# A change to a kernel

A Trainium2 kernel in raw Bass. Each change is traced through the code before it is run; then its result is given, and at the end why.

## The inputs

From the reference program:

~~~python
kernel_name = 'mk_macaron_d1_jaxref_r8_72c62c'
~~~

The reference program's inputs, by name, type and shape:

~~~text
L0_attn_x: float32 [4, 512, 256]
L0_attn_wq_codes: float32 [256, 2048]
L0_attn_wq_scales: float32 [8, 2048]
L0_attn_bq: float32 [2048]
L0_attn_wk_codes: float32 [256, 2048]
L0_attn_wk_scales: float32 [8, 2048]
L0_attn_bk: float32 [2048]
L0_attn_wv_codes: float32 [256, 2048]
L0_attn_wv_scales: float32 [8, 2048]
L0_attn_bv: float32 [2048]
L0_attn_wo_codes: float32 [2048, 256]
L0_attn_wo_scales: float32 [64, 256]
L0_attn_bo: float32 [256]
L0_ffn_router_w: float32 [16, 256]
L0_ffn_gate_w: float32 [16, 256, 128]
L0_ffn_up_w: float32 [16, 256, 128]
L0_ffn_down_w: float32 [16, 128, 256]
L0_ffn_shared_gate_w: float32 [256, 256]
L0_ffn_shared_up_w: float32 [256, 256]
L0_ffn_shared_down_w: float32 [256, 256]
~~~

## The kernel

This version passes the check below. Parts that the changes do not touch are left out, as marked.

~~~python
from contextlib import ExitStack
import concourse.bass as bass
from concourse import mybir
P = 128
F32 = mybir.dt.float32
F32R = mybir.dt.float32r
BF16 = mybir.dt.bfloat16
F16 = mybir.dt.float16
I32 = mybir.dt.int32
U32 = mybir.dt.uint32
ALU = mybir.AluOpType
ACT = mybir.ActivationFunctionType
# ... lines 13 to 16 left out
B, S, D = 4, 512, 256
NTOK = B * S
NT = NTOK // P
KT = D // P
H, HD = 16, 128
QB = S // P
NE, TOPK, FE, FS = 16, 2, 128, 256
HG = 4
NG = H // HG
UNITS = B * H
# ... lines 27 to 29 left out
P_SCALE = 2.0 ** 15
# ... lines 31 to 57 left out
GROUPS = (1, 3) + 5 * (4,)
FIRST_RUN = 4
assert ((QB - 1) * S * TOPK - NE * (P - 1)) / P > 2 * FIRST_RUN - 1
# ... lines 61 to 66 stand in the diff
O_SH = O_XT + 2 * KT * NTOK
# ... lines 68 to 73 stand in the diff
O_RAW = O_PM + QB * S
WORK = O_RAW + 3 * CH
def wait(eng, sem, value):
    if value > 0:
        eng.wait_ge(sem, value)
class Carver:
    def __init__(self, tensor, start=0):
        self.t, self.at = tensor, start
    def cut(self, words):
        a = self.t[:, self.at:self.at + words]
        self.at += words
        return a
class Steps:
    def __init__(self, eng, sem):
        self.eng, self.sem, self.n = eng, sem, 0
    def did(self, ins):
        ins.then_inc(self.sem, 1)
# ... lines 91 to 93 left out
    def link(self, ins):
        self.did(ins)
        self.settle()
class Views:
    pass
SEMAPHORES = (
    "cst_in rw_in rw tri b_in bo_in bo bias w_hi w_lo e_in dv av pool_steps "
    "pre_in pre_mul pre_out "
    "rstd0 rstda rstd1 ve0 vea ve1 lnact xn_act0 xn_acta xn_act1 xn_dve0 xn_dvea xn_dve1 xn_pool1 "
    "xt0 xta xt1 xt_hi0 xt_hia xt_hi1 xt_lo0 xt_loa xt_lo1 "
    "lg0 lg1 lg_sb rk_sb l_read0 l_read1 hot0 hot1 e2 rank0 rank1 cnt pos0 pos1 posp "
    "tt row behind need there blank fill0 gpos empty fill1 scat0 scat_3 toff0 toff1 "
# ... lines 106 to 112 stand in the diff
        def sb(name, shape, dt=F32):
            return ctx.enter_context(nc.sbuf_tensor(name, shape, dt))
        m = Views()
# ... lines 116 to 122 stand in the diff
        work = sb("work", [P, WORK])
        cst = sb("cst", [P, C_N])
        m.cst = cst
        m.ident = cst[:, C_ID:C_ID + P]
        m.iota = cst[:, C_IOTA:C_IOTA + NE]
        m.tri = sb("tri", [P, P], BF16)
        m.one = sb("one", [P, P], BF16)
        m.stats = sb("stats", [P, QB, 6])
        m.mv = sb("mv", [P, NT, 2])
        m.ln = sb("ln", [P, 2, 4, QB])
# ... lines 133 to 137 left out
        m.top = sb("top", [P, QB, 8])
        m.idx = sb("idx", [P, QB, 8], U32)
        m.dl = sb("dl", [P, 3, NT])
        m.wt = sb("wt", [P, TOPK, NT])
        m.pos = sb("pos", [P, TOPK, NT], I32)
        tab = sb("tab", [P, 2 * SEG + 2 + NE + QB])
        runs = sb("runs", [P, QB * NE + 4 * SEG])
        m.tt = sb("tt", [P, 4])
        m.gpos = sb("gpos", [P, TOPK, NT], I32)
        m.fill = sb("fill", [P, 1], I32)
        m.toff = sb("toff", [1, NPAIR], I32)
        m.words = sb("words", [1, WORDS], I32)
        m.need = sb("need", [1, B * RESULTS], I32)
        m.bias = sb("bias", [P, 3, H])
        soft = sb("soft", [P, 3, QB])
        m.mx, m.sm, m.ri = (soft[:, i, :] for i in range(3))
        m.bank = [ctx.enter_context(nc.psum_tensor(f"bank{i}", [P, 512], F32)) for i in range(8)]
# ... lines 155 to 160 stand in the diff
        m.any_rows = [R[:, at:at + NT * D].bitcast(F32) for at in (O_XT, O_Z)]
        m.Wsh = R[:, O_SH:O_Z].rearrange("p (l n) -> p l n", l=2)
        m.sh_words = R[:, O_SH:O_Z].bitcast(F32)
        m.We = R[:, O_Z:O_SMALL].rearrange("p (e l n) -> p e l n", e=NE, l=2)
        c = Carver(R, O_SMALL)
        m.hT = c.cut(2 * 2 * S).rearrange("p (j l n) -> p j l n", j=2, l=2)
# ... lines 167 to 179 stand in the diff
        m.rows = Yw.rearrange("p (t d) -> p t d", t=NT)
        m.sg_later = m.rows[:, NT - 4:NT, :].rearrange("p (j i) d -> p j i d", j=2)
        m.yb = Yw[:, 0:TOPK * QB * D].rearrange("p (b k t d) -> p b k t d", b=1, k=TOPK, t=QB)
        m.yx = R[:, O_Z:O_Z + TOPK * QB * D].bitcast(F32).rearrange("p (k t d) -> p k t d", k=TOPK, t=QB)
# ... lines 184 to 188 left out
        m.planes = Pw.bitcast(F16).rearrange("p (q l n) -> p q l n", q=QB, l=2)
        m.tri_one = Pw[:, 0:2 * P]
        m.rwT = Pw[:, 2 * P:2 * P + KT * NE].rearrange("p (k e) -> p k e", k=KT)
        c = Carver(runs)
        m.count = c.cut(QB * NE).rearrange("p (q e) -> p q e", q=QB)
        m.upto = c.cut(SEG).bitcast(I32).rearrange("p (r e) -> p r e", r=RUNS)
# ... lines 195 to 200 stand in the diff
        m.dnb = c.cut(RESULTS * 2 * D).rearrange("p (b n) -> p b n", b=RESULTS)
        m.hr = c.cut(4 * P).rearrange("p (b j n) -> p b j n", b=2, j=2)
        Rw = work[:, O_RAW:WORK]
        m.stg = [Rw[:, i * CH:(i + 1) * CH] for i in range(3)] + [Pw[:, 0:CH]]
        c = Carver(Rw, 3 * CH - 3 * QB * NE)
        m.lg_sb = c.cut(2 * QB * NE)
# ... lines 207 to 212 stand in the diff
            return s[name]
        for name in SEMAPHORES:
            sem(name)
# ... lines 216 to 219 left out
        m.y_first = [sem(f"y_first{i}") for i in range(B)]
        m.y_in = [sem(f"y_in{i}") for i in range(B)]
        m.raw_in = [sem(f"raw_in{i}") for i in range(4)]
        m.flipped = [sem(f"flip{h}") for h in range(2)]
# ... lines 224 to 263 left out
LANDING = {(0, 0): 0, (0, 2): 2, (0, 3): 3, (1, 0): 0, (1, 1): 1}
def landing(m, f, b, k, i):
    if (f, b) in LANDING:
        q, half = LANDING[f, b], i % 2
        at = q * S + half * D
# ... lines 269 to 284 left out
END = {2: ("Ta", 1, 1), 3: ("V", 5), 4: ("V", 7), 6: ("Ta", 2, 1), 7: ("V", 9), 8: ("V", 11),
# ... lines 286 to 291 left out
STATS = {0: ("a", 1), 4: ("a", 2), 8: ("a", 3), 54: ("1", 0), 58: ("1", 1)}
STATS_END = {61: ("1", 2)}
CHOOSE = {57: 0, 61: 1}
CHOSEN = {59: 0, 62: 1}
RSTD = {u + 1: x for u, x in list(STATS.items()) + list(STATS_END.items())}
def weight_work():
    work = {1: [("o", 0, 0)], 2: [("o", 0, 1)], 3: [("o", 0, 2)], 4: [("o", 0, 3)]}
    for g in range(1, NG):
        first = 16 * g
        for hh in range(HG):
            at = 4 + hh // 2 if g == 1 else first - 8 + hh // 2
            work.setdefault(at, []).append(("v", g, hh))
        for hh in range(HG):
            work.setdefault(first - HG + hh, []).extend([("q", g, hh), ("k", g, hh)])
        for hh in range(HG):
            work.setdefault(first + max(0, hh - 1), []).append(("o", g, hh))
    return work
WEIGHTS_AT = weight_work()
FETCH_LAST = {1: (0, 1, 2), 2: (3, 4, 5), 3: (6, 7)}
BIAS_O = {18: (0,), 19: (1, 2), 20: (3,)}
# ... lines 312 to 324 stand in the diff
                     .rearrange("(p t) d -> p t d", p=P)).then_inc(m.x_in[q], 16)
    def chunk(c):
        wait(sp, s["w_lo"], c - STAGES + 1)
# ... lines 328 to 331 left out
    sp.dma_start(m.rwT[:], t["router"].rearrange("p (k e) -> p k e", k=KT)).then_inc(s["rw_in"], 16)
# ... lines 333 to 338 left out
    sp.dma_start(m.bias[:], t["attn_bias"].rearrange("p (a h) -> p a h", a=3)).then_inc(s["b_in"], 16)
    sp.dma_start(m.xs_dram[0][SPARE:XROWS, :], t["empty"][:, 0:D]).then_inc(s["empty"], 16)
    def empty_spare():
        sp.dma_start(m.xs_dram[1][SPARE:XROWS, :], t["empty"][:, 0:D]).then_inc(s["empty"], 16)
# ... lines 343 to 349 stand in the diff
    def store(f, p):
        sp.wait_ge(s["r_ev"], NPAIR * f + p + 1)
# ... lines 352 to 355 left out
    def part(n):
        b = n % 4
        wait(sp, s["wprep"], n - 3)
        sp.dma_start(m.raw[:, :, b, :], t["parts"][n].rearrange("p (c n) -> p c n", c=2)).then_inc(m.raw_in[b], 16)
# ... lines 360 to 386 left out
    def presplit(e):
        wait(sp, s["pre_mul"], 2 * (e - 1))
        sp.dma_start(m.pre_raw[:, e % 2, :], t["ffn_w"][:, W_SH + e * W_EX:W_SH + (e + 1) * W_EX])\
            .then_inc(s["pre_in"], 16)
    def presplit_out(e):
        sp.wait_ge(s["pre_mul"], 2 * (e + 1))
        sp.dma_start(m.w_dram[e], m.pre_w.rearrange("p l n -> p (l n)")).then_inc(s["pre_out"], 16)
# ... lines 394 to 399 left out
    sp.dma_start(m.sh_dram, m.sh_words).then_inc(s["sh_out"], 16)
    for n in range(4, 3 * HG):
        part(n)
    def expert(e):
        sp.dma_start(m.We[:, e].bitcast(F32).rearrange("p l n -> p (l n)"), m.w_dram[e]).then_inc(s["e_in"], 16)
    sp.wait_ge(s["dn"], 2 * QB)
    sp.wait_ge(s["sh_out"], 16)
    for u in range(UNITS):
# ... lines 408 to 411 left out
        for kind, g, hh in WEIGHTS_AT.get(u + 1, ()):
            part(part_of(kind, g, hh))
        if u == 11:
            sp.wait_ge(s["comb0"], B)
            sp.wait_ge(s["xta"], KT * B)
            sp.dma_start(m.bo, t["bo"].broadcast_to([P, D])).then_inc(s["bo_in"], 16)
        if u + 1 in PRESPLIT:
# ... lines 419 to 454 stand in the diff
        for h in range(2):
            sp.wait_ge(s["comb1"], 2 * b + h + 1)
# ... lines 457 to 460 left out
    sp.wait_ge(s["out"], 2 * 16 * B)
def pool_program(nc, pool, m, s):
# ... lines 463 to 476 left out
    def stored(f, b):
# ... lines 478 to 484 left out
        pool.wait_ge(s["gpos"], TOPK * B * f + TOPK * (b + 1))
# ... lines 486 to 493 left out
    pool.wait_ge(s["xt_hi0"], KT * QB)
# ... lines 495 to 497 left out
    st = Steps(pool, s["pool_steps"])
    pool.wait_ge(s["b_in"], 16)
    nc.gpsimd.tensor_scalar(m.bias[:, 0, :], m.bias[:, 0, :], SM_SCALE, None, ALU.mult).then_inc(s["bias"], 1)
    nc.gpsimd.tensor_scalar(m.bias[:, 2, :], m.bias[:, 2, :], P_SCALE, None, ALU.mult).then_inc(s["bias"], 1)
    values = [("v", 0, i) for i in range(HG)]
    others = [(a, 0, i) for i in range(HG) for a in "qk"]
    def scaled(kind, g, hh):
        n = part_of(kind, g, hh)
        pool.wait_ge(m.raw_in[n % 4], 16 * (n // 4 + 1))
        codes, scales = m.raw[:, 0, n % 4, :], m.raw[:, 1, n % 4, :]
# ... lines 508 to 516 stand in the diff
        else:
            hi, lo = (m.Wh[:, hh, "qko".index(kind), l, :] for l in range(2))
            src = codes
            if g > 0:
                pool.wait_ge(s["y" if kind == "o" else kind], 16 * g - 3 + hh)
        st.link(nc.gpsimd.tensor_copy(hi, src))
        nc.gpsimd.tensor_tensor(lo, src, hi.bitcast(F32), ALU.subtract).then_inc(s["wprep"], 1)
# ... lines 524 to 537 stand in the diff
        src = m.pre_raw[:, e % 2, :]
        hi, lo = (m.pre_w[:, l, :].bitcast(F32R) for l in range(2))
        nc.gpsimd.tensor_copy(hi, src).then_inc(s["pre_mul"], 1)
        pool.wait_ge(s["pre_mul"], 2 * e + 1)
        nc.gpsimd.tensor_tensor(lo, src, m.pre_w[:, 0, :], ALU.subtract).then_inc(s["pre_mul"], 1)
    pool.wait_ge(s["blank"], 16 * BLANKS)
    stored(0, 0)
    pool.wait_ge(s["gu"], 2)
    for j in range(TOPK * QB):
        pool.wait_ge(s["r_ev"], SLOW_FROM + j)
# ... lines 548 to 553 stand in the diff
    pool.wait_ge(s["r_xt"], MOST)
    for j in range(TOPK * QB):
        fetch(0, 1, j)
        if j < HG - 1:
            halved(*values[j + 1])
        else:
            weights(*others[j - HG + 1])
# ... lines 561 to 566 left out
    def normalize(q):
        pool.wait_ge(s["rstd1"], q + 1)
        for i in range(QB * q, QB * q + QB):
            nc.gpsimd.tensor_scalar(m.rows[:, i, :], m.X[:, i, :], m.mv[:, i, 0:1], m.rstd[:, 0, i:i + 1],
                                    ALU.subtract, ALU.mult).then_inc(s["xn_pool1"], 1)
        pool.wait_ge(s["xn_pool1"], QB * (q + 1))
    rank = m.rk_sb.rearrange("p (t e) -> p t e", e=NE).unsqueeze(1).broadcast_to([P, TOPK, QB, NE])
    def positions(q):
        g, hot = nc.gpsimd, m.hot[:, q % 2]
        pool.wait_ge(s["rk_sb"], q + 1)
        st.link(g.tensor_tensor(hot, hot, rank, ALU.mult))
        for n in (8, 4, 2, 1):
            st.link(g.tensor_tensor(hot[:, :, :, 0:n], hot[:, :, :, 0:n], hot[:, :, :, n:2 * n], ALU.add))
# ... lines 580 to 583 left out
            out=m.xs_dram[1], out_offset=bass.IndirectOffsetOnAxis(ap=m.pos[:, k, n:n + 1], axis=0),
            in_=rows_of(q)[:, i, :], in_offset=None).then_inc(s["scat0" if q < QB - 1 else "scat_3"], 16)
    def scatters(q, js):
# ... lines 587 to 595 stand in the diff
        for j in FETCH_LAST.get(t, ()):
            fetch(0, 3, j)
        for b in BIAS_O.get(t, ()):
            if b == 0:
                pool.wait_ge(s["bo_in"], 16)
            pool.wait_ge(s["y_add"], B)
            xb = m.X[:, QB * b:QB * b + QB, :]
            nc.gpsimd.tensor_tensor(xb, xb, m.bo.unsqueeze(1).broadcast_to([P, QB, D]), ALU.add).then_inc(s["bo"], 1)
        if t in PRESPLIT:
            presplit(PRESPLIT[t])
        if t == 55:
            pool.wait_ge(s["pre_out"], 16 * NE)
            pool.wait_ge(s["bo"], B)
# ... lines 609 to 658 left out
def act_program(nc, act, t, m, s):
    X, bank = m.X, m.bank
    lnact = [0]
    def rstd(ph, q):
        ln = m.ln[:, q % 2]
        act.wait_ge(s[f"ve{ph}"], q + 1 - (ph == "a"))
# ... lines 665 to 669 left out
    def normalize(ph, q, dst, tiles):
        act.wait_ge(s[f"rstd{ph}"], q + 1)
        for i in tiles:
            nc.scalar.activation(dst[:, i, :], X[:, QB * q + i, :], ACT.Identity,
                                 bias=m.rstd[:, 1, QB * q + i:QB * q + i + 1],
                                 scale=m.rstd[:, 0, QB * q + i:QB * q + i + 1]).then_inc(s[f"xn_act{ph}"], 1)
    def xt_hi(ph, q, kt, bk):
        act.wait_ge(s[f"xt{ph}"], KT * q + kt + 1)
        if ph == "a" and q in (2, 3):
            act.wait_ge(s["comb0"], q + 1)
        nc.scalar.activation(m.xT[:, 0, kt, q * S:(q + 1) * S], bank[bk][:], ACT.Copy).then_inc(s[f"xt_hi{ph}"], 1)
# ... lines 681 to 686 left out
    def shared(f, k):
        act.wait_ge(s["gu"], 2 * QB * f + k + 1)
        wait(act, s["h_lo"], 2 * QB * f + k - 1)
        nc.scalar.activation(shared_place(m, f, k), halves(bank[gate_bank(f, k)][:]), ACT.Silu).then_inc(s["silu"], 1)
    def shared_hi(f, k):
# ... lines 692 to 695 left out
        else:
            wait(act, s["dn"], 2 * QB * f + 2 * (k // 2))
        nc.scalar.activation(halves(turned_h(m, f, k // 2)[:, k % 2, 0, :]), shared_place(m, f, k), ACT.Copy).then_inc(s["h_hi"], 1)
    def tiles(f):
        for p in range(-1, NPAIR + 2):
            if p + 1 < NPAIR:
                b = (p + 1) % 2
                act.wait_ge(s["r_xt"], NPAIR * f + p + 2)
                wait(act, s["r_gu"], NPAIR * f + p)
# ... lines 705 to 709 left out
            if 0 <= p < NPAIR:
                b = p % 2
                act.wait_ge(s["r_gu"], NPAIR * f + p + 1)
                wait(act, s["r_ht"], NPAIR * f + p - 1)
# ... lines 714 to 717 left out
            if 0 <= p - 1 < NPAIR:
                b = (p - 1) % 2
                act.wait_ge(s["r_ht"], NPAIR * f + p)
                wait(act, s["r_dn"], NPAIR * f + p - 2)
                nc.scalar.activation(m.hrT[:, b, 0, :], bank[4 + b][:, 0:2 * P], ACT.Copy)\
                    .then_inc(s["r_hhi"], 1)
            if 0 <= p - 2:
                b = (p - 2) % RESULTS
                act.wait_ge(s["r_dn"], NPAIR * f + p - 1)
                wait(act, m.put[b], PUT_F * f + 16 * ((p - 2) // RESULTS))
# ... lines 728 to 781 left out
    def v_hi(n, bk=0):
        act.wait_ge(s["v"], n + 1)
        wait(act, s["o"], 4 * (n // 4) - 4)
        nc.scalar.activation(m.V[:, n // 4 % 2, 0, n % 4, :], bank[bk][:], ACT.Copy).then_inc(s["v_hi"], 1)
    def qk_hi(bk, dst, name, u, which):
        h = HG * group_of(u) + u % HG
        act.wait_ge(s[name], u + 1)
        wait(act, s["s"], 4 * u)
        nc.scalar.activation(dst[:, 0, :], bank[bk][:], ACT.Identity, bias=m.bias[:, which, h:h + 1],
                             scale=1.0).then_inc(s[f"{name}_hi"], 1)
    def exp_(u, qb):
        act.wait_ge(s["max"], 4 * u + (qb + 1))
        wait(act, s["rsum"], 2 * (u - 1) + qb // 2 + 1)
        nc.scalar.activation(s_bank(m, qb)[:], s_bank(m, qb)[:], ACT.Exp, bias=m.mx[:, qb:qb + 1], scale=1.0,
                             accum_out=m.sm[:, qb:qb + 1]).then_inc(s["exp"], 1)
    def scaled(u, half):
        done = 4 * u + 2 * half + 2
        pair = slice(2 * half, 2 * half + 2)
        act.wait_ge(s["exp"], done)
        nc.scalar.activation(m.sm[:, pair], m.sm[:, pair], ACT.Copy, scale=1.0 / P_SCALE).then_inc(s["sums"], 1)
    def p_a(u, qb):
        act.wait_ge(s["rsum"], 2 * u + qb // 2 + 1)
        wait(act, m.flipped[qb // 2], 16 * u)
        nc.scalar.activation(m.planes[:, qb, 0, :], s_bank(m, qb)[:], ACT.Copy, scale=m.ri[:, qb:qb + 1])\
            .then_inc(s["p_a"], 1)
    def o_hi(u):
        h = HG * group_of(u) + u % HG
        act.wait_ge(s["o"], u + 1)
        wait(act, s["y"], u)
        nc.scalar.activation(m.oT[:, 0, :], bank[1][:], ACT.Identity, bias=m.bias[:, 2, h:h + 1],
                             scale=1.0).then_inc(s["o_hi"], 1)
    def extra(event, bk):
# ... lines 814 to 816 left out
        elif kind in ("Ta", "T1"):
            xt_hi(kind[1], *at, bk)
        elif kind == "L1":
            act.wait_ge(s["lg1"], at[0] + 1)
            wait(act, s["l_read1"], at[0])
            nc.scalar.activation(m.lg_sb, bank[bk][:, 0:2 * QB * NE], ACT.Copy).then_inc(s["lg_sb"], 1)
        else:
            act.wait_ge(s["rank1"], at[0] + 1)
            wait(act, s["posp"], at[0])
            nc.scalar.activation(m.rk_sb, bank[bk][:, 0:QB * NE], ACT.Copy).then_inc(s["rk_sb"], 1)
    act.wait_ge(s["bias"], 2)
# ... lines 828 to 845 left out
    for u in range(1, PERIODS):
        turned = u - 1 in END and END[u - 1][0] in ("Ta", "T1")
# ... lines 848 to 893 left out
def dve_program(nc, dve, m, s):
    X, bank = m.X, m.bank
    v_ = nc.vector
    st = Steps(dve, s["dv"])
# ... lines 898 to 909 left out
    def variance(ph, q):
        v_.tensor_scalar(m.ln[:, q % 2, 0, :], m.mv[:, QB * q:QB * q + QB, 1], LN_EPS, None, ALU.add)\
            .then_inc(s[f"ve{ph}"], 1)
    lnact = [0]
    def rstd(ph, q):
# ... lines 915 to 918 left out
        dve.wait_ge(s[f"ve{ph}"], q + 1 - (ph == "a"))
        st.link(v_.scalar_tensor_tensor(out=a, in0=ve, scalar=-0.5, in1=r0, op0=ALU.mult, op1=ALU.mult))
        st.link(v_.tensor_tensor(b, a, r0, ALU.mult))
        st.link(v_.scalar_tensor_tensor(out=m.rstd[:, 0, tiles], in0=b, scalar=1.5, in1=r0, op0=ALU.add, op1=ALU.mult))
        v_.scalar_tensor_tensor(out=m.rstd[:, 1, tiles], in0=m.mv[:, tiles, 0], scalar=-1.0,
                                in1=m.rstd[:, 0, tiles], op0=ALU.mult, op1=ALU.mult).then_inc(s[f"rstd{ph}"], 1)
    def rstd_step(u, step):
        if u not in RSTD:
            return
        ph, q = RSTD[u]
# ... lines 929 to 940 left out
        else:
            st.settle()
            v_.scalar_tensor_tensor(out=m.rstd[:, 1, tiles], in0=m.mv[:, tiles, 0], scalar=-1.0,
                                    in1=m.rstd[:, 0, tiles], op0=ALU.mult, op1=ALU.mult).then_inc(s[f"rstd{ph}"], 1)
    def root(ph, q):
# ... lines 946 to 954 left out
        v_.scalar_tensor_tensor(out=m.rstd[:, 1, tiles], in0=m.mv[:, tiles, 0], scalar=-1.0,
                                in1=m.rstd[:, 0, tiles], op0=ALU.mult, op1=ALU.mult).then_inc(s[f"rstd{ph}"], 1)
    def normalize(ph, q, dst, tiles):
        for i in tiles:
            n = QB * q + i
            v_.tensor_scalar(dst[:, i, :], X[:, n, :], m.mv[:, n, 0:1], m.rstd[:, 0, n:n + 1],
                             ALU.subtract, ALU.mult).then_inc(s[f"xn_dve{ph}"], 1)
    def xt_lo(ph, q, kt, bk):
        dve.wait_ge(s[f"xt_hi{ph}"], KT * q + kt + 1)
        part = m.xT[:, :, kt, q * S:(q + 1) * S]
        v_.tensor_tensor(part[:, 1], bank[bk][:], part[:, 0].bitcast(F32), ALU.subtract)\
            .then_inc(s[f"xt_lo{ph}"], 1)
    split = iter(range(NCHUNK))
    def split_lo(count):
        for _, c in zip(range(count), split):
            hi, lo = chunk_place(m, c)
            dve.wait_ge(s["w_hi"], c + 1)
            v_.tensor_tensor(lo, m.stg[c % STAGES], hi.bitcast(F32), ALU.subtract).then_inc(s["w_lo"], 1)
# ... lines 973 to 1007 left out
    base = c1[:, C_S:C_S + NE]
# ... lines 1009 to 1017 left out
        st.link(v_.scalar_tensor_tensor(out=m.own, in0=m.iota, scalar=c1[:, C_FILL:C_FILL + 1],
                                        in1=count[:, QB - 1, :], op0=ALU.is_equal, op1=ALU.mult))
# ... lines 1020 to 1023 left out
        at = ahead
        st.link(v_.tensor_tensor(at, cum, length, ALU.subtract))
        st.link(v_.scalar_tensor_tensor(out=at, in0=at, scalar=float(P), in1=m.begin[:, 0:SEG], op0=ALU.mult,
                                        op1=ALU.subtract))
# ... lines 1028 to 1031 left out
    def needs(f):
# ... lines 1033 to 1050 left out
        v_.tensor_scalar(m.need[:], stores[0:1, :], 16.0, float(PUT_F * f), ALU.mult, ALU.add).then_inc(s["need"], 1)
    def in_tiles(f, k, q):
# ... lines 1053 to 1064 left out
        v_.tensor_tensor(m.gpos[:, k, tokens], m.pos[:, k, tokens], m.skipped, ALU.add).then_inc(s["gpos"], 1)
# ... lines 1066 to 1070 left out
        st.did(v_.scalar_tensor_tensor(out=by_run(m.begin[:, 0:SEG])[:, 1:RUNS], in0=m.upto[:, 0:RUNS - 1], scalar=float(P),
                                       in1=base.unsqueeze(1).broadcast_to([P, RUNS - 1, NE]), op0=ALU.mult, op1=ALU.add))
# ... lines 1073 to 1076 left out
        st.link(v_.scalar_tensor_tensor(out=ahead, in0=length, scalar=float(-P), in1=ahead, op0=ALU.mult, op1=ALU.add))
# ... lines 1078 to 1085 left out
        at = TABLE[0]
# ... lines 1087 to 1097 left out
    def shared_mul(f, k):
        dve.wait_ge(s["silu"], 2 * QB * f + k + 1)
        sg = shared_place(m, f, k)
        v_.tensor_tensor(sg, halves(bank[up_bank(f, k)][:]), sg, ALU.mult).then_inc(s["h"], 1)
# ... lines 1102 to 1106 left out
    def shared_add(f, step):
        for i in range(2):
            dve.wait_ge(s["dn"], 2 * QB * f + 2 * step + i + 1)
            x2 = X[:, QB * step + 2 * i:QB * step + 2 * i + 2, :].rearrange("p t d -> p (t d)")
            v_.scalar_tensor_tensor(out=x2, in0=bank[down_bank(f, step, i)][:], scalar=0.5, in1=x2, op0=ALU.mult, op1=ALU.add)\
                .then_inc(s["x_add"], 1)
    def tiles(f):
        for p in range(-1, NPAIR + 1):
# ... lines 1115 to 1125 left out
            if 0 <= p < NPAIR:
# ... lines 1127 to 1129 left out
                v_.tensor_tensor(m.hr[:, b], up, m.hr[:, b], ALU.mult).then_inc(s["r_h"], 1)
# ... lines 1131 to 1134 left out
            if p - 2 in range(B * TOPK):
                in_tiles(f, p % TOPK, (p - 2) // TOPK)
            if p == B * TOPK + 2:
                choice_weights(f)
            if 0 <= p - 1:
                b = (p - 1) % 2
                dve.wait_ge(s["r_hhi"], NPAIR * f + p)
                v_.tensor_tensor(m.hrT[:, b, 1, :], bank[4 + b][:, 0:2 * P], m.hrT[:, b, 0, :].bitcast(F32),
# ... lines 1143 to 1148 stand in the diff
            if k == 0 and (f, b) not in ((1, 2), (1, 3)):
                dve.wait_ge(s["x_add"], 2 * QB * f + 2 * (b + 1))
            st.settle()
        n = QB * b + i
        ins = v_.scalar_tensor_tensor(out=X[:, n, :], in0=landing(m, f, b, k, i), scalar=m.wt[:, k, n:n + 1],
                                      in1=X[:, n, :], op0=ALU.mult, op1=ALU.add)
        if f == 1 and k == 1 and i % 2 == 1:
            ins.then_inc(s["comb1"], 1)
        elif f == 0 and k == 1 and i == QB - 1:
            ins.then_inc(s["comb0"], 1)
# ... lines 1159 to 1184 left out
    v_.tensor_tensor(m.rw[:, :, 1, :], m.rwT[:], m.rw[:, :, 0, :].bitcast(F32), ALU.subtract).then_inc(s["rw"], 1)
# ... lines 1186 to 1224 left out
    tables_row(0)
    behind()
    counted_first(CNT)
# ... lines 1228 to 1233 stand in the diff
    shared_h(0, 3)
    root("a", 0)
    shared_mul(0, 4)
# ... lines 1237 to 1245 left out
    shared_lo(0, 6)
    shared_mul(0, 7)
    shared_lo(0, 7)
# ... lines 1249 to 1255 stand in the diff
        dve.wait_ge(s[f"{name}_hi"], u + 1)
        v_.scalar_tensor_tensor(out=dst[:, 1, :], in0=bank[bk][:], scalar=m.bias[:, which, h:h + 1],
                                in1=dst[:, 0, :].bitcast(F32), op0=ALU.add, op1=ALU.subtract)\
            .then_inc(s[f"{name}_lo"], 1)
    def max_(u, qb):
        dve.wait_ge(s["s"], 4 * u + (qb + 1))
        wait(dve, s["exp"], 4 * u + qb - 3)
        v_.reduce_max(m.mx[:, qb:qb + 1], s_bank(m, qb)[:], AX_X, negate=True).then_inc(s["max"], 1)
    def rsum(u, half):
        done = 4 * u + 2 * half + 2
        pair = slice(2 * half, 2 * half + 2)
        dve.wait_ge(s["sums"], 2 * u + half + 1)
        wait(dve, s["p_a"], done - 4)
        wait(dve, s["p_b"], done - 4)
        v_.reciprocal(m.ri[:, pair], m.sm[:, pair]).then_inc(s["rsum"], 1)
    def p_b(u, qb):
        dve.wait_ge(s["p_a"], 4 * u + (qb + 1))
        wait(dve, m.flipped[qb // 2], 16 * u)
        v_.scalar_tensor_tensor(out=m.planes[:, qb, 1, :], in0=s_bank(m, qb)[:], scalar=m.ri[:, qb:qb + 1],
                                in1=m.planes[:, qb, 0, :], op0=ALU.mult, op1=ALU.subtract).then_inc(s["p_b"], 1)
    def y_add(it):
        b = it % B
        dve.wait_ge(s["y"], 4 * it + 4)
        if B <= it < 2 * B:
# ... lines 1280 to 1286 stand in the diff
        ins.then_inc(s["y_add"], 1)
    def extra(event, bk):
        kind, *at = event
        if kind == "V":
            v_lo(*at, bk)
        elif kind in ("Ta", "T1"):
            xt_lo(kind[1], *at, bk)
    def block_taken(u, i):
        ph, q = STATS[u]
        if i == 0:
            if ph == "a":
                combined(q)
            else:
                dve.wait_ge(s["y_add"], 13 + q)
# ... lines 1301 to 1316 left out
    dve.wait_ge(s["bias"], 2)
# ... lines 1318 to 1342 left out
    for u in range(1, PERIODS):
# ... lines 1344 to 1365 left out
        if u + 1 < UNITS:
            bias_lo(0, m.kT, "k", u + 1, 1)
        rstd_step(u, 3)
        if u < UNITS:
            between(u, 0)
            p_b(u, 2)
            between(u, 1)
            p_b(u, 3)
            if u in LATE:
# ... lines 1375 to 1380 stand in the diff
            ph, q = STATS_END[u]
            dve.wait_ge(s["y_add"], 13 + q)
            st.settle()
            statistics(ph, q)
            variance(ph, q)
        if u == UNITS:
            choose(1, 2, lg4(bank[3][:, 0:2 * QB * NE]))
    positions(1, 2, K0)
    y_add(UNITS // 4 - 1)
    dve.wait_ge(s["y_add"], UNITS // 4)
# ... lines 1391 to 1425 left out
    dve.wait_ge(s["comb1"], 2 * B)
# ... lines 1427 to 1435 left out
def pe_program(nc, pe, m, s):
    bank, xT, ident = m.bank, m.xT, m.ident
    def transposed(ph, q, kt, bk, src):
        for i in range(QB):
            last = nc.tensor.transpose(bank[bk][:, i * P:(i + 1) * P], src[:, i, kt * P:(kt + 1) * P], ident)
        last.then_inc(s[f"xt{ph}"], 1)
    rows_of = lambda q: m.rows[:, QB * q:QB * q + QB, :]
    xna = lambda b: m.xna[:, b % 2]
    def logits(f, q, out):
        n = 2 * NE
        for kt in range(KT):
            pe.wait_ge(s[f"xt_lo{f}"], KT * q + kt + 1)
# ... lines 1448 to 1460 left out
        at = (1 + QB * q) * NE
# ... lines 1462 to 1473 left out
        at, row = TABLE[0], m.cst[:, C_ROW:C_ROW + NPAIR + WORDS]
# ... lines 1475 to 1479 left out
    def gate_up(f, k):
# ... lines 1481 to 1483 left out
        elif (f, k) != (1, 6):
            wait(pe, s["h"], 2 * QB * f + k - 1)
# ... lines 1486 to 1490 left out
    def down(f, step):
        pe.wait_ge(s["h_lo"], 2 * QB * f + step * 2 + 2)
        h_ = turned_h(m, f, step)
        for i in range(2):
            if (f, step) != (1, 3):
                wait(pe, s["x_add"], 2 * QB * f + 2 * (step - 1) + i + 1)
# ... lines 1497 to 1508 left out
    def tiles(f, word):
        def expert(tile):
            return pe.snap((word[tile // 4] >> (6 * (tile % 4))) & (NE - 1), min_val=0, max_val=NE - 1)
        for p in range(-1, NPAIR + 2):
            if p + 1 < NPAIR:
                b = (p + 1) % 2
                wait(pe, s["r_xlo"], NPAIR * f + p)
# ... lines 1516 to 1524 left out
            if 0 <= p < NPAIR:
# ... lines 1526 to 1532 left out
                wait(pe, s["r_h"], NPAIR * f + p - 1)
# ... lines 1534 to 1542 left out
            if 0 <= p - 1 < NPAIR:
                b = (p - 1) % 2
                pe.wait_ge(s["r_h"], NPAIR * f + p)
                wait(pe, s["r_hlo"], NPAIR * f + p - 2)
# ... lines 1547 to 1549 left out
            if 0 <= p - 2:
# ... lines 1551 to 1555 left out
                wait(pe, s["r_ev"], NPAIR * f + p - 3)
# ... lines 1557 to 1566 left out
    def first(q):
        pe.wait_ge(s["xn_act0"], QB * (q + 1) - 2)
        pe.wait_ge(s["xn_dve0"], 2)
        for kt in range(KT):
            wait(pe, s["xt_lo0"], KT * (q - 1) + kt + 1)
            transposed("0", q, kt, kt, rows_of(q))
    def first_logits(q):
        wait(pe, s["l_read0"], q)
        logits(0, q, L0)
    def first_ranks(q):
        wait(pe, s["pos0"], q)
# ... lines 1578 to 1615 left out
    def proj(u, which, bk, name):
        b, hh = batch_of(u), u % HG
        w_ = m.Wh[:, hh, which].rearrange("p l (k n) -> p l k n", k=KT)
        tok = slice(b * S, (b + 1) * S)
        product(nc, bank[bk][:], [(w_[:, 0, kt, :], w_[:, 1, kt, :], xT[:, 0, kt, tok], xT[:, 1, kt, tok])
                                  for kt in range(KT)]).then_inc(s[name], 1)
    def v_block(n, bk=0):
        it, jb = n // 4, n % 4
        pe.wait_ge(s["wprep"], (it // B) * PARTS_G + HG)
        pe.wait_ge(s["xt_loa"], KT * (it % B) + KT)
        tok = slice((it % B) * S + jb * P, (it % B) * S + (jb + 1) * P)
        par = (it // B) % 2
        product(nc, bank[bk][:], [(xT[:, 0, kt, tok], xT[:, 1, kt, tok], m.Wv[:, par, 0, kt, :], m.Wv[:, par, 1, kt, :])
                                  for kt in range(KT)]).then_inc(s["v"], 1)
    def scores(u, qb):
        wait(pe, s["p_b"], 4 * (u - 1) + qb + 1)
        q = slice(qb * P, (qb + 1) * P)
# ... lines 1633 to 1645 stand in the diff
        hh = u % HG
        pe.wait_ge(s["wprep"], part_of("o", group_of(u), hh) + 1)
        pe.wait_ge(s["o_lo"], u + 1)
        if hh == 0:
            wait(pe, s["y_add"], u // 4)
        wh, wl = (m.Wh[:, hh, 2, l, :] for l in range(2))
        for qb in range(QB):
            out = bank[6 + qb // 2][:, (qb % 2) * D:(qb % 2 + 1) * D]
            oh, ol = (m.oT[:, l, qb * P:(qb + 1) * P] for l in range(2))
            nc.tensor.matmul(out, oh, wh, start=(hh == 0 and qb % 2 == 0), stop=False)
            nc.tensor.matmul(out, oh, wl, start=False, stop=False)
            ins = nc.tensor.matmul(out, ol, wh, start=False, stop=(hh == HG - 1 and qb % 2 == 1))
        ins.then_inc(s["y"], 1)
# ... lines 1659 to 1674 left out
    def read(event):
        kind, *at = event
        if kind == "K":
            pe.wait_ge(s["k_lo"], at[0] + 1)
        elif kind == "V":
            pe.wait_ge(s["v_lo"], at[0] + 1)
        elif kind in ("Ta", "T1"):
            pe.wait_ge(s["xt_lo" + kind[1]], KT * at[0] + at[1] + 1)
# ... lines 1683 to 1686 left out
    def prepared(u):
        pe.wait_ge(s["wprep"], part_of("k", group_of(u), u % HG) + 1)
        if group_of(u) == 0:
            pe.wait_ge(s["xt_loa"], KT * (batch_of(u) + 1))
    prepared(0)
    pe.wait_ge(s["xt_loa"], KT)
# ... lines 1693 to 1698 left out
    pe.wait_ge(s["k_lo"], 1)
    pe.wait_ge(s["q_lo"], 1)
# ... lines 1701 to 1703 left out
    pe.wait_ge(s["v_lo"], 2)
# ... lines 1705 to 1714 left out
    for u in range(1, PERIODS):
        if u - 1 in LATE:
            read(LATE[u - 1])
        if u < UNITS:
            pe.wait_ge(s["k_lo"], u + 1)
            pe.wait_ge(s["q_lo"], u + 1)
            for qb in range(QB):
                scores(u, qb)
        if u + 1 < UNITS:
            prepared(u + 1)
            wait(pe, s["o_lo"], u - 1)
# ... lines 1726 to 1731 left out
        if u in LATE:
            pe.wait_ge(s["p_b"], 4 * u + 1)
            extra(LATE[u], 2)
        if u == UNITS:
            pe.wait_ge(s["p_b"], 4 * UNITS)
            logits(1, 2, bank[3][:, 0:2 * QB * NE])
        if u + 1 < UNITS:
            pe.wait_ge(s["q_lo"], u + 2)
        if u <= UNITS:
            pe.wait_ge(s["v_lo"], 4 * ((u - 1) // 4) + 4)
# ... lines 1742 to 1748 left out
    pe.wait_ge(s["sh_in"], 16)
# ... lines 1750 to 1763 left out
    pe.wait_ge(s["y_add"], UNITS // 4)
# ... lines 1765 to 1789 left out
def kernel(**inputs):
# ... lines 1791 to 1803 left out
    def part(kind, h):
# ... lines 1805 to 1833 left out
~~~

## The check

Each version is built for the chip and then run in the instruction-level simulator with its race detector on. The run must end, and the outputs must be finite and agree with the reference within bounds. A version can fail by a data race, a semaphore race, a deadlock, NaN or inf, wrong values, a read of memory that it has not written, or a refusal by the build. The simulator fills memory that was never written with NaN and refuses most reads of bytes that still belong to an earlier tile.

## Change 1, to the kernel above

~~~diff
--- before.py
+++ after.py
@@ -61,6 +61,10 @@
 MOST = 20
 assert ((QB - 1) * S * TOPK + NE * (P - 1)) // P <= 2 * MOST
 BLANKS = -(-(NR - 2 * FIRST_RUN) * P // REGION)
+SMALLEST = 1e-30
+EXPONENT = 23
+UP = 127 + 11 + 63
+DOWN = 254 - UP - 15
 COMBINE_AT = {21: (0, 1, 2), 22: (3, 4, 5), 23: (6, 7)}
 SLOW_FROM = 9
 O_XT = 0
@@ -68,6 +72,8 @@
 O_Z = O_SH + 2 * W_SH
 O_SMALL = O_Z + NE * 2 * W_EX
 O_T1 = O_Z + 25600
+FREE = 8192
+O_V = O_Z + FREE + 2 * 2 * KT * HG * HD
 R_WORDS = O_SMALL + 3072
 Y_WORDS = NT * D
 O_PM = Y_WORDS
@@ -106,7 +112,7 @@
     "gu silu h h_hi h_lo dn x_add "
     "r_xt r_xhi r_xlo r_gu r_silu r_h r_ht "
     "r_hhi r_hlo r_dn r_ev comb0 comb1 out "
-    "wprep q k v s o y q_hi q_lo k_hi k_lo v_hi v_lo max exp sums rsum p_a p_b cast_pool o_hi o_lo y_add sh_out sh_in"
+    "wprep q k v s o y q_hi q_lo k_hi k_lo v_hi v_lo max exp sums rsum p_a p_b peak_out peak_in total alpha o_hi o_lo y_add sh_out sh_in"
 ).split()
 def build(nc, t):
     with ExitStack() as ctx:
@@ -116,7 +122,9 @@
         m.X = sb("X", [P, NT, D])
         with nc.sbuf_tensor("under_sh", [P, O_SH], F32), \
              nc.sbuf_tensor("turned0", [P, 2, 2, 2, QB, P], F16) as turned0, \
-             nc.sbuf_tensor("under_1", [P, O_T1 - O_SH - QB * S], F32), \
+             nc.sbuf_tensor("under_v", [P, O_V - O_SH - QB * S], F32), \
+             nc.sbuf_tensor("V", [P, 2, 2, QB, HG * HD], F16) as m.V, \
+             nc.sbuf_tensor("under_1", [P, O_T1 - O_V - 2 * QB * HG * HD], F32), \
              nc.sbuf_tensor("turned1", [P, 2, 2, 2, QB, P], F16) as turned1:
             m.turned = (turned0, turned1)
         R = sb("R", [P, R_WORDS], F32R)
@@ -155,6 +163,7 @@
         m.xs_dram = [nc.dram_tensor(f"xs_dram{f}", (XROWS, D), F32, kind="Internal").ap() for f in range(2)]
         m.xs_words = [xs.rearrange("n (d w) -> (n d) w", w=1) for xs in m.xs_dram]
         m.y_tiles = nc.dram_tensor("y_tiles", (NR * P, D), F32, kind="Internal").ap()
+        m.peak_dram = nc.dram_tensor("peak_dram", (NG, P), F32, kind="Internal").ap()
         m.sh_dram = nc.dram_tensor("sh_dram", (P, 2 * W_SH), F32, kind="Internal").ap()
         m.w_dram = nc.dram_tensor("w_dram", (NE, P, 2 * W_EX), F32, kind="Internal").ap()
         m.xT = R[:, O_XT:O_SH].rearrange("p (l k n) -> p l k n", l=2, k=KT)
@@ -167,13 +176,13 @@
         c = Carver(R, O_SMALL)
         m.xsT = c.cut(2 * 2 * 2 * KT * P).rearrange("p (b l j n) -> p b l j n", b=2, l=2, j=2)
         m.hrT = c.cut(2 * 2 * 2 * P).rearrange("p (b l n) -> p b l n", b=2, l=2)
-        c = Carver(R, O_Z)
+        c = Carver(R, O_Z + FREE)
         m.Wv = c.cut(2 * 2 * KT * HG * HD).rearrange("p (g l k n) -> p g l k n", g=2, l=2, k=KT)
-        m.V = c.cut(2 * 2 * QB * HG * HD).rearrange("p (i l b n) -> p i l b n", i=2, l=2, b=QB)
+        assert c.at == O_V
+        c.cut(2 * QB * HG * HD)
         m.Wh = c.cut(HG * 3 * 2 * PART).rearrange("p (h a l n) -> p h a l n", h=HG, a=3, l=2)
         m.qT = c.cut(2 * S).rearrange("p (l n) -> p l n", l=2)
         m.kT = c.cut(2 * S).rearrange("p (l n) -> p l n", l=2)
-        m.PT = c.cut(2 * QB * S).rearrange("p (l b n) -> p l b n", l=2, b=QB)
         m.oT = c.cut(2 * S).rearrange("p (l n) -> p l n", l=2)
         assert c.at == O_T1 and O_T1 + QB * S <= R_WORDS and QB * S <= 2 * W_SH
         Yw = work[:, 0:Y_WORDS]
@@ -195,6 +204,7 @@
         m.length, m.cum, m.ahead = c.cut(SEG), c.cut(SEG), c.cut(SEG)
         c = Carver(tab)
         m.begin, m.shift, m.own, m.skipped = c.cut(SEG + 1), c.cut(SEG), c.cut(NE), c.cut(QB)
+        m.alpha = m.own[:, 0:2 * NG].rearrange("p (g n) -> p g n", g=NG)
         assert CH <= 4 * D
         m.sg_first = Pw[:, 4 * D:4 * D + 2 * S].rearrange("p (j n) -> p j n", j=2)
         c = Carver(Pw)
@@ -207,6 +217,8 @@
         m.rk_sb = c.cut(QB * NE)
         m.hT2 = m.xT[:, :, :, 0:S].rearrange("p l j n -> p j l n")
         m.raw = Rw[:, 0:2 * 4 * PART].rearrange("p (c b n) -> p c b n", c=2, b=4)
+        m.peaks = m.raw[:, 1, 0, :]
+        m.peak = m.raw[:, 1, 1, 0:4]
         s = {}
         def sem(name):
             s[name] = ctx.enter_context(nc.semaphore(name if len(name) > 2 else f"a_{name}"))
@@ -312,13 +324,13 @@
 PRESPLIT = {21: 0, 22: 1, 23: 2, 26: 3, 27: 4, 33: 5, 34: 6, 35: 7, 36: 8, 37: 9, 38: 10, 39: 11, 42: 12, 43: 13,
             49: 14, 50: 15}
 assert sorted(PRESPLIT.values()) == list(range(NE))
+EXPERT_AT = {30: 0, 31: 1, 41: 2, 45: 3, 46: 4, 52: 5, 60: 6, 61: 7, 62: 8}
 EMPTY_FROM = 3
+SCALED = {6: 1, 26: 2, 42: 3}
 def part_of(kind, g, hh):
     return g * PARTS_G + {"v": hh, "q": HG + 2 * hh, "k": HG + 2 * hh + 1, "o": 3 * HG + hh}[kind]
 def whole_block(m, u, l, kb):
-    return m.turned[u % 2][:, :, :, l, kb, :]
-def whole_into(m, l, kb):
-    return m.PT[:, l, kb, :].rearrange("p (h q n) -> p h q n", h=2, q=2)
+    return m.turned[u % 2][:, :, :, l, kb, :].rearrange("p h q n -> p (h q) n")
 def sync_program(nc, sp, t, m, s):
     def x_load(q):
         sp.dma_start(m.X[:, QB * q:QB * q + QB, :], t["x"][q * S:(q + 1) * S, :]
@@ -343,7 +355,7 @@
     def flip(u, half):
         sp.wait_ge(s["p_a"], QB * u + 2 * half + 2)
         sp.wait_ge(s["p_b"], QB * u + 2 * half + 2)
-        wait(sp, s["cast_pool"], 8 * (u - 1))
+        wait(sp, s["o"], u - 1)
         sp.dma_start_transpose(m.turned[u % 2][:, half].rearrange("p q l b n -> p (q l b) n"),
                                m.planes[:, 2 * half:2 * half + 2].rearrange("p q l n -> p (q l n)"))\
             .then_inc(m.flipped[half], 16)
@@ -419,36 +431,30 @@
             presplit(PRESPLIT[u + 1])
         if u == EMPTY_FROM:
             empty_spare()
-        if u == 51:
-            sp.wait_ge(s["pre_out"], 16 * NE)
-            sp.wait_ge(s["v"], 48)
-            expert(0)
-        if u == 60:
-            sp.wait_ge(s["v"], 64)
-            expert(1)
-        if u == 61:
-            sp.wait_ge(s["o"], UNITS - 4)
-            expert(2)
-        if u == 62:
-            expert(3)
-            expert(4)
-    sp.wait_ge(s["cast_pool"], 8 * (UNITS - 1))
+        if u in EXPERT_AT:
+            e = EXPERT_AT[u]
+            sp.wait_ge(s["pre_out"], 16 * (e + 1))
+            if e >= 5:
+                sp.wait_ge(s["v"], 48 if e == 5 else 64)
+            if e == 8:
+                sp.wait_ge(s["o"], UNITS - 4)
+            expert(e)
+    sp.wait_ge(s["o"], UNITS - 1)
     sp.dma_start(m.sh_words, m.sh_dram).then_inc(s["sh_in"], 16)
     sp.wait_ge(s["k"], UNITS)
     sp.wait_ge(s["q"], UNITS)
-    sp.wait_ge(s["y"], UNITS - 3)
-    expert(8)
     sp.wait_ge(s["s"], 4 * UNITS)
+    expert(15)
+    sp.wait_ge(s["y"], UNITS - 2)
+    expert(11)
+    sp.wait_ge(s["y"], UNITS - 1)
     expert(12)
-    sp.wait_ge(s["y"], UNITS - 2)
+    sp.wait_ge(s["o"], UNITS)
     expert(9)
-    sp.wait_ge(s["o"], UNITS)
-    for e in (13, 14, 15, 5, 6, 7):
-        expert(e)
-    sp.wait_ge(s["y"], UNITS - 1)
     expert(10)
     sp.wait_ge(s["y"], UNITS)
-    expert(11)
+    expert(13)
+    expert(14)
     tile_loads(1)
     for b in range(B):
         out_v = t["out"][b * S:(b + 1) * S, :].rearrange("(p t) d -> p t d", p=P)
@@ -508,9 +514,32 @@
         if kind == "q":
             st.link(nc.gpsimd.tensor_scalar(scales, scales, SM_SCALE, None, ALU.mult))
         st.link(nc.gpsimd.tensor_tensor(codes, codes, scales, ALU.mult))
+    def fold(a, n):
+        while n > 1:
+            n //= 2
+            st.link(nc.gpsimd.tensor_tensor(a[:, 0:n], a[:, 0:n], a[:, n:2 * n], ALU.add))
+    def group_scale(g):
+        squares, one_head = m.peaks, m.raw[:, 1, 2, :]
+        for i in range(HG):
+            codes = m.raw[:, 0, part_of("v", g, i) % 4, :]
+            st.link(nc.gpsimd.tensor_tensor(one_head if i else squares, codes, codes, ALU.mult))
+            if i:
+                st.link(nc.gpsimd.tensor_tensor(squares, squares, one_head, ALU.add))
+        fold(squares, KT * HD)
+        nc.gpsimd.dma_start(m.peak_dram[g:g + 1, :].rearrange("a p -> p a"), squares[:, 0:1])\
+            .then_inc(s["peak_out"], 16)
+        pool.wait_ge(s["peak_out"], 16 * (g + 1))
+        nc.gpsimd.dma_start(squares[:, 0:P], m.peak_dram[g:g + 1, :].broadcast_to([P, P])).then_inc(s["peak_in"], 16)
+        pool.wait_ge(s["peak_in"], 16 * (g + 1))
+        fold(squares, P)
+        nc.gpsimd.tensor_scalar(m.peak[:, 0:1], squares[:, 0:1], SMALLEST, None, ALU.add).then_inc(s["total"], 1)
+        pool.wait_ge(s["alpha"], 2 * g + 2)
+        heads = m.bias[:, 2, HG * g:HG * g + HG]
+        st.link(nc.gpsimd.tensor_scalar(heads, heads, m.alpha[:, g, 0:1], None, ALU.mult))
     def halved(kind, g, hh):
         codes = m.raw[:, 0, part_of(kind, g, hh) % 4, :]
         if kind == "v":
+            st.link(nc.gpsimd.tensor_scalar(codes, codes, m.alpha[:, g, 0:1], None, ALU.mult))
             wait(pool, s["v"], 16 * g - 16)
             hi, lo = (m.Wv[:, g % 2, l, :, hh * HD:(hh + 1) * HD] for l in range(2))
             src = codes.rearrange("p (k n) -> p k n", k=KT)
@@ -524,14 +553,15 @@
     def weights(kind, g, hh):
         scaled(kind, g, hh)
         halved(kind, g, hh)
-    def cast(u, l, kb):
-        nc.gpsimd.tensor_copy(whole_into(m, l, kb), whole_block(m, u, l, kb)).then_inc(s["cast_pool"], 1)
-    def casts(u):
+    def value_weights(g, hh):
+        scaled("v", g, hh)
+        if hh == HG - 1:
+            group_scale(g)
+            for i in range(HG):
+                halved("v", g, i)
+    def turned(u):
         for half in range(2):
             pool.wait_ge(m.flipped[half], 16 * (u + 1))
-        wait(pool, s["o"], u)
-        for kb, l in ((0, 0), (0, 1), (1, 0), (1, 1), (2, 0), (2, 1), (3, 0), (3, 1)):
-            cast(u, l, kb)
     def presplit(e):
         pool.wait_ge(s["pre_in"], 16 * (e + 1))
         wait(pool, s["pre_out"], 16 * e)
@@ -548,6 +578,7 @@
         fetch(0, 0, j)
     for value in values:
         scaled(*value)
+    group_scale(0)
     pool.wait_ge(s["r_dn"], NPAIR)
     halved(*values[0])
     stored(0, 1)
@@ -587,9 +618,12 @@
         for j in js:
             place(q, j // QB, j % QB)
     for t in range(1, UNITS + 1):
-        casts(t - 1)
-        for part in WEIGHTS_AT.get(t, ()):
-            weights(*part)
+        turned(t - 1)
+        for kind, g, hh in WEIGHTS_AT.get(t, ()):
+            if kind == "v":
+                value_weights(g, hh)
+            else:
+                weights(kind, g, hh)
         if t == 1:
             stored(0, 3)
             pool.wait_ge(s["gu"], 8)
@@ -1143,6 +1177,16 @@
                                  ALU.subtract).then_inc(s["r_hlo"], 1)
             for j in COMBINE_AT.get(p, ()):
                 combine_block(f, 0, j // QB, j % QB)
+    def scale_of(g):
+        power, unit = m.peak[:, 1:2].bitcast(I32), 2.0 ** EXPONENT
+        dve.wait_ge(s["total"], g + 1)
+        st.link(v_.tensor_scalar(power, m.peak[:, 0:1].bitcast(I32), EXPONENT, None, ALU.logical_shift_right))
+        st.link(v_.tensor_scalar(power, power, 1.0, None, ALU.add))
+        st.link(v_.tensor_scalar(power, power, 1, None, ALU.logical_shift_right))
+        v_.tensor_scalar(m.alpha[:, g, 0:1].bitcast(I32), power, -unit, UP * unit, ALU.mult, ALU.add)\
+            .then_inc(s["alpha"], 1)
+        v_.tensor_scalar(m.alpha[:, g, 1:2].bitcast(I32), power, unit, DOWN * unit, ALU.mult, ALU.add)\
+            .then_inc(s["alpha"], 1)
     def combine_block(f, b, k, i):
         if i == 0:
             dve.wait_ge((m.y_first, m.y_in)[k][b], 16 * QB * (f + 1))
@@ -1228,6 +1272,7 @@
     split_lo(NCHUNK)
     tiles(0)
     xna = lambda b: m.xna[:, b % 2]
+    scale_of(0)
     shared_h(0, 2)
     combined(0)
     statistics("a", 0)
@@ -1249,7 +1294,7 @@
     def v_lo(n, bk=0):
         dve.wait_ge(s["v_hi"], n + 1)
         par = n // 4 % 2
-        v_.tensor_tensor(m.V[:, par, 1, n % 4, :], bank[bk][:], m.V[:, par, 0, n % 4, :].bitcast(F32), ALU.subtract)\
+        v_.tensor_tensor(m.V[:, par, 1, n % 4, :], bank[bk][:], m.V[:, par, 0, n % 4, :], ALU.subtract)\
             .then_inc(s["v_lo"], 1)
     def bias_lo(bk, dst, name, u, which):
         h = HG * group_of(u) + u % HG
@@ -1280,7 +1325,7 @@
             dve.wait_ge(s["bo"], b + 1)
         for i in range(2):
             x2 = X[:, QB * b + 2 * i:QB * b + 2 * i + 2, :].rearrange("p t d -> p (t d)")
-            ins = v_.scalar_tensor_tensor(out=x2, in0=bank[6 + i][:], scalar=1.0 / P_SCALE, in1=x2,
+            ins = v_.scalar_tensor_tensor(out=x2, in0=bank[6 + i][:], scalar=m.alpha[:, it // B, 1:2], in1=x2,
                                           op0=ALU.mult, op1=ALU.add)
             if i == 0:
                 st.did(ins)
@@ -1375,6 +1420,8 @@
                 extra(LATE[u], 2)
             between(u, 2)
             between(u, 3)
+        if u in SCALED:
+            scale_of(SCALED[u])
         if 5 <= u < UNITS and u % 4 == 1:
             y_add(u // 4 - 1)
         if u in STATS_END:
@@ -1633,13 +1680,16 @@
         product(nc, s_bank(m, qb)[:], [(m.qT[:, 0, q], m.qT[:, 1, q], m.kT[:, 0, :], m.kT[:, 1, :])])\
             .then_inc(s["s"], 1)
     def pv(u, kb):
-        pe.wait_ge(s["cast_pool"], 8 * u + 2 * kb + 2)
+        if kb == 0:
+            for half in range(2):
+                pe.wait_ge(m.flipped[half], 16 * (u + 1))
         hh, par = u % HG, (u // HG) % 2
         vh, vl = (m.V[:, par, l, kb, hh * HD:(hh + 1) * HD] for l in range(2))
-        ph, pl = m.PT[:, 0, kb, :], m.PT[:, 1, kb, :]
-        nc.tensor.matmul(bank[1][:], vh, ph, start=(kb == 0), stop=False)
-        nc.tensor.matmul(bank[1][:], vh, pl, start=False, stop=False)
-        ins = nc.tensor.matmul(bank[1][:], vl, ph, start=False, stop=(kb == QB - 1))
+        ph, pl = (whole_block(m, u, l, kb) for l in range(2))
+        out = bank[1][:].rearrange("p (a n) -> p a n", a=QB)
+        nc.tensor.matmul(out, vh, ph, start=(kb == 0), stop=False)
+        nc.tensor.matmul(out, vh, pl, start=False, stop=False)
+        ins = nc.tensor.matmul(out, vl, ph, start=False, stop=(kb == QB - 1))
         if kb == QB - 1:
             ins.then_inc(s["o"], 1)
     def out_proj(u):
~~~

### Trace

1. Hunks in order.
- Constants SMALLEST, EXPONENT, UP=201, DOWN=254-201-15=38; FREE=8192 and O_V.
- Semaphores: cast_pool leaves; peak_out, peak_in, total and alpha arrive.
- V becomes an F16 tensor overlaid on R, and PT goes.
- New peak_dram; Wv, Wh, qT and kT move.
- alpha lies in m.own; peaks and peak lie in m.raw.
- EXPERT_AT and SCALED are added, and whole_block becomes 3-D.
- flip waits on o.
- Expert loads are reordered.
- Pool gets fold, group_scale, value_weights and turned.
- DVE gets scale_of, a changed v_lo and a changed y_add scalar.
- PE's pv reads turned directly.

2. Layout. PART=256, since the old carve 4096+8192+6144+1024+1024+4096+1024 equals 25600. New offsets from O_Z: Wv 8192..12288, V ..16384, Wh ..22528, qT ..23552, kT ..24576, oT ..25600. `assert c.at == O_V` holds (8192+4096), and so does O_T1. The overlay puts turned0 at O_SH (4096 halves, 2048 words), under_v up to O_V, and V as 8192 halves = 4096 words. under_1 removes exactly O_V plus 4096, so turned1 lands at O_T1. There is no growth.

3. Do the moved attention buffers hit live phase-0 experts? The first writer is Pool's `halved(*values[0])`, after `pool.wait_ge(s["r_dn"], NPAIR)`, when every routed down product has read We. V, qT and kT are written from products that need wprep, so they follow. oT keeps its place.

4. Expert loads, with 2*W_EX = 1536 words (from the We layout: 768 weights per partition twice). e0..e4 end at 7680, inside FREE. yx and any_rows also start at O_Z, but Wv stood there from the end of phase 0 in the old layout. Their use in the left-out lines cannot be seen; loads begin only at u=30.
- e5 (7680..9216) meets Wv parity 0, last read by group 2: v>=48. Group 3 writes parity 1.
- e6 and e7 reach 12288: v>=64.
- e8 (12288..13824) is V parity 0, last used by units 56..59: o>=60.
- e9 (13824..15360) meets V parity 1: o>=64.
- e10 (15360..16896) meets V parity 1 and Wh head 0: o 64, y 63.
- e11 (16896..18432) meets heads 0 and 1: y 62.
- e12 meets heads 1 and 2: y 63.
- e13 meets heads 2 and 3: y 64.
- e14 meets head 3 and qT: y 64, s 256.
- e15 meets qT and kT: s 256.

Each wait precedes its load in queue order, and all sixteen experts appear once. pre_out >= 16(e+1) is not ambiguous, because Pool waits pre_out 16e before refilling pre_w.

5. turned buffers. flip(u) waits o >= u-1, so pv(0..u-2) are done; turned[u%2] was last read by pv(u-2). At u=0 and 1 there is no wait, as with 8*(u-1). At u=63 it waits 62, covering pv(61). The sh_words load waits o>=63, and turned0's last reader is pv(62). turned1 is read by pv(63); the later xsT writes follow PE transposes, and matmuls complete in program order.

6. Can PE's `m.flipped[half] >= 16*(u+1)` be met by mixed DMA increments? flip(u+1) needs p_a(u+1), and ACT's p_a waits flipped 16*(u+1). At most one increment set per half is in flight, so the wait is unambiguous.

7. pv operands. whole_block gives [P,2,2,P] with strides 2048 and 1024, which merge to [P,4,128]; the output is bank 1 viewed as [P,4,128], 512 columns. Both operands are F16 in SBUF. hi·hi, hi·lo and lo·hi are kept. v_hi writes V through a wait on o for the same parity, unchanged.

8. Raw slots. For g=1, parts 16..19 occupy slots 0..3. part(19) needs wprep 16, which o(0,3) gives at t=4, before the held v parts, so sync is not stuck. part(20) needs wprep 17, so slot 0, holding peaks, is not refilled until halved(v,1,0), after the alpha wait. Slot 1 (peak) needs 18. Slot 2 (one_head) needs 19. The scales overwritten there were consumed by linked multiplies.

9. group_scale. Squares are linked, folded 256 to 1, and stored to the peak_dram row; the read waits 16*(g+1) and returns on peak_in, also waited. The Trainium skill demands the completion semaphore between a DMA and a DMA that reads its result, and both waits are there. The second fold covers 128 words, all written by the broadcast. `total` guards DVE's read. peak[:,1:2] is written by DVE before it is read.

10. Deadlock? group_scale(0) on Pool waits alpha 2, produced after DVE's tiles(0). tiles(0) combines batch 0 at p=21..23, using fetch(0,0,j), issued earlier. g=1: Pool t=5 waits for the end of DVE period 6. That period needs flip(5), y_add(0) with wprep 16, and group-0 weights; wprep 16 and the group-0 weights are done by t=4. Presplit 3 belongs to t=26; DVE period 26 does not need flip(26), so even a sync stall there is harmless. g=3 at 41/42 is the same shape. Group-g V products are needed only near unit 16g; their event table is partly left out.

11. Values. With T=2^(2x), E=127+2x and power is about 64+x. The alpha exponent field is 201-64-x=137-x, or alpha about 2^10/sqrt(T), at most about 2^11. A normalised row has norm 16, so |v| is at most 32768, below the F16 limit. The other factor has field 102+x; the product is 2^(10-25)=2^-15, exactly 1/P_SCALE. The fp32 arithmetic on multiples of 2^23 is exact, so the skill's 2^24 warning for integers in VectorE does no harm here. SMALLEST keeps E at 27 or more. Shifts get integer immediates and the add a float.

12. Bias. heads of group g are multiplied once, after the P_SCALE multiply, on Pool. ACT's o_hi reads them only after o, hence after v, wprep and the linked multiply. Older groups' columns are disjoint. y_add(it) uses alpha[:, it//B], and it//B is the group.

13. Is m.own live beside alpha? Its printed write uses count[:, QB-1], a final count; phase 0 does it before tiles(0), hence before scale_of(0). In phase 1 the last batch's logits need y_add(15), the last alpha reader. positions(1,2,K0) precedes that y_add, and its body is left out; nothing printed writes own there.

14. Removed cast_pool waits: flip, pv and the sh load are each replaced. Pool's o wait also goes, but its Wv and Wh writes keep waits on v, q, k and y. Semaphores grow by three net.

15. Weighing. No printed access is left unordered. The riskiest new one is alpha inside m.own, which the batch-3 dependency of the final count closes, partly through unseen lines. Next is Pool's blocking wait on alpha, closed by the SCALED periods. The forecast is a pass.

Verdict before the run: it passes the check (chance of passing: 82 in 100).

### Result

The version passed the check. It also gave the right result on a Trainium2 chip.

## Why change 1 passed

A near version was refused by the build:

~~~text
AssertionError: ran out of SBUF while allocating tensor peaks (dt.float32[128, 256]); need 1024B, have 64B (base=229280, top=229344)
  line 1866, in kernel: build(nc, t)
  line 156, in build: m.peaks = sb("peaks", [P, KT * HD])
  line 118, in sb: return ctx.enter_context(nc.sbuf_tensor(name, shape, dt))
~~~

From that version to this one (the hunks that bear on the fault; 10 others are left out):

~~~diff
--- before.py
+++ after.py
@@ -154,7 +158,4 @@
         m.need = sb("need", [1, B * RESULTS], I32)
         m.bias = sb("bias", [P, 3, H])
-        m.peaks = sb("peaks", [P, KT * HD])
-        m.peak = sb("peak", [P, 4])
-        m.alpha = sb("alpha", [P, NG, 2])
         soft = sb("soft", [P, 3, QB])
         m.mx, m.sm, m.ri = (soft[:, i, :] for i in range(3))
@@ -203,4 +205,5 @@
         c = Carver(tab)
         m.begin, m.shift, m.own, m.skipped = c.cut(SEG + 1), c.cut(SEG), c.cut(NE), c.cut(QB)
+        m.alpha = m.own[:, 0:2 * NG].rearrange("p (g n) -> p g n", g=NG)
         assert CH <= 4 * D
         m.sg_first = Pw[:, 4 * D:4 * D + 2 * S].rearrange("p (j n) -> p j n", j=2)
@@ -215,4 +218,6 @@
         m.hT2 = m.xT[:, :, :, 0:S].rearrange("p l j n -> p j l n")
         m.raw = Rw[:, 0:2 * 4 * PART].rearrange("p (c b n) -> p c b n", c=2, b=4)
+        m.peaks = m.raw[:, 1, 0, :]
+        m.peak = m.raw[:, 1, 1, 0:4]
         s = {}
         def sem(name):
~~~

The version could most easily have broken on SBUF space. The near version gave the scale work tensors of its own: `peaks` 256 words (1024 B), `peak` 16 B and `alpha` 32 B per partition, 1072 B together. The message says that at `peaks` only 64 B remained (229344 − 229280). The rule is the allocator's, and comes from the message.

This version drops those three and borrows dead bytes. `m.peaks = m.raw[:, 1, 0, :]` and `m.peak = m.raw[:, 1, 1, 0:4]` lie in scale slots, and `m.alpha = m.own[:, 0:2 * NG]` takes 8 of 16 words. After that, only `soft` (48 B) is allocated in SBUF.

The borrowed slots hold because `part(n)` waits for `wprep` at n − 3. For group 1, `part(20)` needs 17 and `part(21)` needs 18. Those increments come from `halved`, which runs after `pool.wait_ge(s["alpha"], 2 * g + 2)`. The printed write to `m.own` needs the last batch's count, which in phase 1 comes after the last `y_add` reading alpha; a left-out body there is not shown. The near version's run shows only the refusal. What a refill of a borrowed slot without these waits would do is not run.

The trace in hindsight. The forecast was right. Step 2, "There is no growth", closes the space risk in one line; steps 8 and 13 close the overlays it depends on. One slip, in step 11: alpha "at most about 2^11" should be below 2^11/sqrt(T); alpha itself exceeds 2^11 when T is below 1/4. The 32768 bound uses the correct form and stands. Steps 4, 10 and 13 rested partly on left-out lines (the use of `yx` and `any_rows`, the event table, the body of `positions`). The simulator pass settles those doubts for the run it made.

To carry over. When a change adds scratch to a nearly full SBUF, add up the new bytes against what is left. If the scratch borrows an existing buffer, find the wait that delays the next refill of that buffer until the last scratch read.
